# A change to a kernel

A Trainium2 kernel in raw Bass. Each change is traced through the code before it is run; then its result is given, and at the end why.

## The inputs

From the reference program:

~~~python
kernel_name = 'mk_cond_resid_d4_seqx_r4_10edf6'
~~~

The reference program's inputs, by name, type and shape:

~~~text
x: float32 [32, 64, 512]
itok_Bx257_0_4111: int32 [32, 257]
itok_B_37_3939: int32 [32]
itok_B_0_7: int32 [32]
itok_B_0_3: int32 [32]
itok_B_0_6: int32 [32]
L0_cond_Wq: float32 [512, 512]
L0_cond_Wk: float32 [256, 512]
L0_cond_Wv: float32 [256, 512]
L0_cond_Wo: float32 [512, 512]
L0_cond_q_norm_scale: float32 [64]
L0_cond_k_norm_scale: float32 [64]
L0_cond_k_blocks: float32 [4112, 4, 16, 64]
L0_cond_v_blocks: float32 [4112, 4, 16, 64]
L1_cond_weights: float32 [8, 64, 64]
L2_cond_W_base: float32 [512, 512]
L2_cond_Wt: float32 [512, 512]
L2_cond_A: float32 [4, 16, 512]
L2_cond_B_w: float32 [4, 512, 16]
L2_cond_Wp: float32 [512, 512]
L2_cond_scaling: float32 [4]
L3_cond_W: float32 [512, 512]
L3_cond_A: float32 [8, 16, 512]
L3_cond_Bm: float32 [8, 512, 16]
L3_cond_scalings: float32 [8]
~~~

## The kernel

This version passes the check below. Parts that the changes do not touch are left out, as marked.

~~~python
import concourse.bass as bass
from concourse import mybir
from contextlib import ExitStack
import numpy as np
NB, NT, D = 32, 64, 512
G, HD = 4, 64
BLOCK, WINDOW, NSLOT = 16, 256, 257
NPOOL = 16 * NSLOT
TILES = NB // 2
C = D // 128
WS = 21
NW = 5
WK = WS * BLOCK
CH = 3
KP = WK // CH
PAIRS = 2 * KP // BLOCK
SINGLES = KP // BLOCK
PAIR_W = 8 * (PAIRS - 1) + KP
SINGLE_W = 16 * (SINGLES - 1) + KP
NE2, NE3, RANK = 4, 8, 16
STAGES = 3
RING = 8
NONE = 4096
NEG = 1.0e30
_WIDTHS = [[("inv", 32), ("tpos", 1), ("wpos", 1), ("win", 1), ("toff", NW * BLOCK), ("code", 1)],
# ... lines 26 to 28 left out
CONST, NCONST = {}, [0, 0, 0]
# ... lines 30 to 35 left out
    def put(name, a):
        k, c, w = CONST[name]
        t[k][:a.shape[0], c:c + w] = a.reshape(a.shape[0], w)
# ... lines 39 to 66 left out
class Tile:
    def __init__(self, j, c, size=4):
        self.j, self.c, self.size = j, c, size
    def n(self, per, plus):
        return self.j * (self.size * per) + (per * self.c + plus)
    def part(self, u):
        return 2 * self.c + u
    def b(self, u, per, plus):
        return self.j * (2 * self.size * per) + (per * self.part(u) + plus)
    def ring(self, u, pieces):
        q, r = divmod(self.part(u), RING)
        return r, self.j * (16 * pieces) + 16 * pieces * (q + 1)
def after(eng, sem, value):
    if not isinstance(value, int) or value > 0:
        eng.wait_ge(sem, value)
def build(nc, xt, xtok, kvrows, wkv, wq, wo, qs, ks, w1, wb, wt, a2t, b2t, wpt, s2, w3, a3t, b3t, s3,
          table, kvl, picks, const, constf, constl, out):
    f32, i32, f16, f32r = mybir.dt.float32, mybir.dt.int32, mybir.dt.float16, mybir.dt.float32r
    ALU, ACT, AX = mybir.AluOpType, mybir.ActivationFunctionType, mybir.AxisListType.X
    ctx = ExitStack()
    with ctx:
        def sb(name, shape, dt=f32):
            return ctx.enter_context(nc.sbuf_tensor(name, shape, dt))
        def sem(name):
            return ctx.enter_context(nc.semaphore(name))
        newkv = nc.dram_tensor("newkv", [NB * NT, 2 * G * HD], f32).ap()
        newkv_t = newkv.rearrange("(n p) f -> n p f", p=128)
        cst = [sb("cst", [128, NCONST[0]]), sb("cst_few", [NB, NCONST[1]]), sb("cst_late", [128, NCONST[2]])]
        def con(name, rows=128):
            k, c, w = CONST[name]
            return cst[k][0:rows, c:c + w]
        ident = con("ident")
        w1_tab = nc.dram_tensor("w1_tab", [8, 64, 64], f32).ap()
        down2_tab = nc.dram_tensor("down2_tab", [NE2, 128, C, RANK], f32).ap()
        down3_tab = nc.dram_tensor("down3_tab", [NE3, 128, C, RANK], f32).ap()
        up2_tab = nc.dram_tensor("up2_tab", [NE3 * NE2 * RANK, 512], f32).ap()
        up3_tab = nc.dram_tensor("up3_tab", [NE3 * RANK, 512], f32).ap()
        wide = sb("wide", [128, 2, C, 512])
        wt_s, wpt_s = wide[:, 0], wide[:, 1]
# ... lines 106 to 136 left out
        xt_s = [sb("xt_s0", [128, C, 128])]
# ... lines 138 to 147 left out
        w1i = [sb(f"w1i{i}", [128, 128]) for i in range(2)]
        m23_s = [sb(f"m23_{w}", [128, C, 512], f32r) for w in ("hi", "lo")]
        wq_s = [sb(f"wq_{w}", [128, C, 512], f32r) for w in ("hi", "lo")]
        xq_s = [sb(f"xq_{w}", [128, C, 128], f32r) for w in ("hi", "lo")]
        wo_s = [sb(f"wo_{w}", [128, C, 512], f32r) for w in ("hi", "lo")]
        qt_s = sb("qt_s", [128, 512])
        early_ctx = ctx.enter_context(ExitStack())
        def early(name, shape, dt=f32):
            return early_ctx.enter_context(nc.sbuf_tensor(name, shape, dt))
        wkv_s = early("wkv_s", [128, C, 512])
        kvo = [early(f"kvo{i}", [128, 512]) for i in range(4)]
        costab["k"], sintab["k"] = early("kcos", [128, TILES, 64]), early("ksin", [128, TILES, 64])
        xq_first = early("xq_first", [128, C, 128])
        xt_s += [early(f"xt_s{i}", [128, C, 128]) for i in range(1, 4)]
        stage = [early(f"stage{i}", [128, 512]) for i in range(STAGES)]
        w1_s = early("w1_s", [64, 8, 64])
        setup_ctx = ctx.enter_context(ExitStack())
        def setup(name, shape, dt=f32):
            return setup_ctx.enter_context(nc.sbuf_tensor(name, shape, dt))
        ang = setup("ang", [128, TILES, 32])
# ... lines 168 to 178 left out
        setup_ctx.close()
        wb_s = early("wb_s", [128, C, 512])
        w3_s = early("w3_s", [128, C, 512])
        b3_s = early("b3_s", [128, 512])
        a3_s = early("a3_s", [128, C, 128])
        down2_s = early("down2_s", [128, NE2, C, RANK])
        down3_s = early("down3_s", [128, NE3, C, RANK])
        up2t_s = early("up2t_s", [128, C, 2, 64])
        up2_s = early("up2_s", [128, 512])
        cross = early("cross", [128, 64])
        cross_s = early("cross_s", [128, NE3, 64])
        a2_s = early("a2_s", [128, C, 64])
        b2_s = early("b2_s", [128, C, 64])
        early_ctx.close()
        windows_more = sb("windows_more", [128, 4 * CH * 512])
        kv_s = [w[0:KP, CH * 512 * i:CH * 512 * (i + 1)].rearrange("p (c n) -> p c n", c=CH)
                for w in (windows, windows_more) for i in range(4)]
        up_s = [sb(f"up_s{i}", [128, 512]) for i in range(NE3 // 2)]
        kt_s = [sb(f"kt_s{p}", [128, WK]) for p in range(2)]
        mask = [sb(f"mask{i}", [128, WK]) for i in range(2)]
        xtok_s = sb("xtok_s", [128, 512])
        down_sel = [sb(f"down_sel{i}", [128, C, 64]) for i in range(2)]
        pt_s = [sb(f"pt_s{i}", [KP, CH, 128]) for i in range(G)]
        up_sel = [sb(f"up_sel{i}", [128, 512]) for i in range(2)]
        ot_s = [sb(f"ot_{w}", [128, 4, 128], f32r) for w in ("hi", "lo")]
        x1 = sb("x1", [128, 512])
        x2t = sb("x2t", [128, C, 128])
        x2s = [sb(f"x2_{w}", [128, C, 128], f32r) for w in ("hi", "lo")]
        zm = sb("zm", [128, 128])
        xo = sb("xo", [128, 512])
        gb = [ctx.enter_context(nc.psum_tensor(f"gb{i}", [128, 512], f32)) for i in range(2)]
        sbk = [ctx.enter_context(nc.psum_tensor(f"sbk{i}", [128, 512], f32)) for i in range(2)]
        tb = [ctx.enter_context(nc.psum_tensor(f"tb{i}", [128, 512], f32)) for i in range(2)]
        ob = [ctx.enter_context(nc.psum_tensor(f"ob{i}", [128, 512], f32)) for i in range(2)]
        names = """l_const l_few l_late l_table l_kvc l_kv l_scale l_wt l_wpt l_wb l_w3 l_ab3 l_w1 l_scl l_picks
            set_dve blk_ready zeroed tab_ready sin_done slot_ready scale_ready qtab_ready
            blkd_ready blkrow_mm blkrow_ev covered same_ready rows0_ready rows1_ready later_ready lose_mm wcode_ready win_mm rows_ready
            idx_mm idx_ready down2_mm down2_ev down3_mm down3_ev up2t_mm up2t_ev up2_mm up2_ev cross_mm cross_ev cross_ready
            wb_ident w3_ident w1_ident m23_mm m23_hi m23_lo b3_scaled up_mm up_ev up_stored tabs_stored split_hi split_lo
            ka_mm k_sq k_copied k_ss k_ms k_rstd k_t2 k_n k_rot
            wo_begun q_mm q_sq q_ss q_ms q_rstd q_n q_t2 q_rot qt_mm qt_ready l_xq xq_hi xq_lo
            kt_mm kt_ev s_mm mask_band mask_ready negs_ready exp_done rinv_ready prob_ready
            pt_mm pt_ev pv_mm ot_hi ot_lo idx_copied
            wo_mm x1_ready l_xtok l1_mm x2_hi x2_lo x2_ready z_mm z_ready out_mm xo_ready stored""".split()
        S = {n: sem(n) for n in names}
        l_wkv = [sem(f"l_wkv{i}") for i in range(C)]
        l_stage = [sem(f"l_stage{i}") for i in range(STAGES)]
        l_xt = [sem(f"l_xt{i}") for i in range(4)]
        kv_stored = [sem(f"kv_stored{i}") for i in range(4)]
        kv_old = [sem(f"kv_old{i}") for i in range(RING)]
# ... lines 229 to 231 left out
        def wait_alone(eng, *waits):
            waits = [(sem, v if isinstance(v, int) else eng.snap(eng.to_reg(v)))
                     for sem, v in waits if not isinstance(v, int) or v > 0]
            if waits:
                eng.wait_ge(S["l_const"], 16)
                for sem, v in waits:
                    eng.wait_ge(sem, v)
        splits = [(w[0][:, c], w[1][:, c], src[:, c]) for w, src in ((wq_s, wq), (wo_s, wo)) for c in range(C)]
        HALF_A = TILES // 2
        def angle_table(eng, w, n):
            a, b = n // 2, n % 2
            tab, wave = ((costab, cosx), (costab, cosx), (sintab, nsinx), (sintab, sinx))[n]
            scale = nscale[w][:, 32 * (a ^ b):32 * (a ^ b) + 32].unsqueeze(1).to_broadcast([128, TILES, 32])
            return eng.tensor_tensor(tab[w][:, :, 32 * b:32 * b + 32], wave[:], scale, ALU.mult)
        @block.sync
        def _(sp):
            def load_xt(n, i):
                sp.dma_start(xt_s[i][:], xt[n]).then_inc(l_xt[i], 16)
            load_xt(0, 0)
            for c in range(C):
                sp.dma_start(wkv_s[:, c], wkv[:, c]).then_inc(l_wkv[c], 16)
            load_xt(1, 1)
            sp.wait_ge(l_wkv[2], 16)
            for i in range(2, 4):
                load_xt(i, i)
            for w, src in (("q", qs), ("k", ks)):
                sp.dma_start(nscale[w][:], src.partition_broadcast(128)).then_inc(S["l_scale"], 16)
            def store_kv(n):
                sp.wait_ge(S["k_rot"], n + 1)
                sp.dma_start(newkv_t[n], kvo[n % 4][:]).then_inc(kv_stored[n % 4], 16)
            pieces = [(w1_s[:], w1.rearrange("s a b -> a s b"), "l_w1")]
            pieces += [(wt_s[:, c], wt[:, c], "l_wt") for c in range(C)] + [(a2_s[:], a2t, "l_wt")]
            pieces += [(wpt_s[:, c], wpt[:, c], "l_wpt") for c in range(C)] + [(b2_s[:], b2t, "l_wpt")]
            late_pieces = [(w[:, c], src[:, c], name) for c in range(C) for w, src, name in ((wb_s, wb, "l_wb"), (w3_s, w3, "l_w3"))]
            late_pieces += [(a3_s[:], a3t, "l_ab3"), (b3_s[:], b3t, "l_ab3")]
            for n in range(TILES):
                if n < TILES - 4:
                    sp.wait_ge(S["ka_mm"], n + 1)
                    load_xt(n + 4, n % 4)
                if n >= 2:
                    store_kv(n - 2)
                if n == 0:
                    sp.dma_start(xq_first[:], xt[0]).then_inc(S["l_xq"], 16)
                if n == TILES - 3:
                    sp.wait_ge(S["ka_mm"], TILES - 3)
                    sp.dma_start(xt_s[0][:], xt[1]).then_inc(S["l_xq"], 16)
                i = n if n < STAGES else n - 4 if n - 4 >= STAGES else len(splits)
                if i < len(splits):
                    if i >= STAGES:
                        sp.wait_ge(S["split_lo"], i - STAGES + 1)
                    sp.dma_start(stage[i % STAGES][:], splits[i][2]).then_inc(l_stage[i % STAGES], 16)
                if n == HALF_A:
                    sp.wait_ge(S["qtab_ready"], 1)
                    sp.wait_ge(S["rows_ready"], 1)
                    sp.wait_ge(S["rows0_ready"], 1)
                    sp.wait_ge(S["later_ready"], 1)
                for dst, src, name in pieces[max(n - 1, 0):n] + late_pieces[2 * max(n - HALF_A, 0):2 * max(n - HALF_A + 1, 0)]:
                    sp.dma_start(dst, src).then_inc(S[name], 16)
            store_kv(TILES - 2)
# ... lines 291 to 297 left out
            def store_up_tables():
                for e in range(NE3 // 2):
                    sp.wait_ge(S["up_ev"], e + 1)
                    sp.dma_start(up2_tab[128 * e:128 * e + 128], up_s[e][:]).then_inc(S["up_stored"], 16)
                sp.wait_ge(S["up_stored"], 16 * NE3 // 2)
            def load_xq(n, before):
                after(sp, S["xq_lo"], before)
                sp.dma_start(xt_s[0][:], xt[n]).then_inc(S["l_xq"], 16)
            def load_picked(t, layer=True, up=True):
                i = t.c % 2
# ... lines 308 to 320 left out
            def store_out(n, ready):
                sp.wait_ge(S["xo_ready"], ready)
                sp.dma_start(out[n], xo[:]).then_inc(S["stored"], 16)
# ... lines 324 to 355 left out
        def _(pool):
# ... lines 357 to 360 left out
            def root(w, h, value):
                pool.wait_ge(S[w + "_ms"], value)
                nc.gpsimd.tensor_tensor(nr[w]["rstd"][:], nr[w]["ms"][:], half[:, 0:h], ALU.pow).then_inc(S[w + "_rstd"], 1)
            P = nc.gpsimd
# ... lines 365 to 373 left out
            def add_identity(w, loaded, done):
                pool.wait_ge(S[loaded[0]], loaded[1])
                for c in range(C):
                    d = w[:, c, 128 * c:128 * c + 128]
                    last = P.tensor_tensor(d, d, ident, ALU.add)
                last.then_inc(S[done], 1)
# ... lines 380 to 408 left out
            def copy_index(t, u, k):
                i = (t.part(u) + k) % RING
                n = t.b(u, 1, k)
                src = idx_all[:, n:n + 1, :] if isinstance(n, int) else idx_all[:, bass.ds(n, 1), :]
                nc.gpsimd.tensor_copy(idx_b[i][:], src.rearrange("p a k -> p (a k)")).then_inc(S["idx_copied"], 1)
            kvpairs = kvrows.rearrange("(n a) f -> n (a f)", a=2)
            def gather_pair(t, u, k):
                r, done = t.ring(u + k, 2)
                nc.gpsimd.indirect_dma_start(
                    kv_s[r][:, 0:2, :].rearrange("p a f -> p (a f)"), None, kvpairs,
                    bass.IndirectOffsetOnAxis(ap=idx_b[r][:, 0:1], axis=0),
                    bounds_check=NPOOL * BLOCK // 2 - 1, oob_is_err=False).then_inc(kv_old[r], 16)
            def gather_single(t, u, k):
                r, done = t.ring(u + k, 2)
                nc.gpsimd.indirect_dma_start(
                    kv_s[r][:, 2, :], None, kvrows, bass.IndirectOffsetOnAxis(ap=idx_b[r][:, CH:CH + 1], axis=0),
                    bounds_check=NPOOL * BLOCK - 1, oob_is_err=False).then_inc(kv_old[r], 16)
            def gather_new(t, u, k):
                r, done = t.ring(u + k, CH)
                for c in range(CH):
                    nc.gpsimd.indirect_dma_start(
                        kv_s[r][:, c, :], None, newkv, bass.IndirectOffsetOnAxis(ap=idx_b[r][:, (1, 2, 4)[c]:(1, 2, 4)[c] + 1], axis=0),
                        bounds_check=NB * NT - 1, oob_is_err=False).then_inc(kv_new[r], 16)
# ... lines 432 to 457 left out
            def lay_over(t, u, k):
                r, done = t.ring(u + k, 2)
                wait_alone(pool, (kv_old[r], done))
                gather_new(t, u, k)
# ... lines 462 to 501 left out
        def _(act):
# ... lines 503 to 506 left out
            act.dma_start(cst[1][:], constf).then_inc(S["l_few"], 16)
            for d, s in ((scl2[0:64], s2), (scl2[64:128], s2), (scl3[:], s3)):
                act.dma_start(d, s).then_inc(S["l_scl"], 16)
            act.dma_start(picks_s[:], picks).then_inc(S["l_picks"], 16)
            def key_copy(n):
                i = n % 4
                act.wait_ge(S["ka_mm"], n + 1)
                after(act, kv_stored[i], 16 * (n // 4))
                nc.scalar.activation(kvo[i][:], gb[n % 2][:], ACT.Copy).then_inc(S["k_copied"], 1)
            def key_square(n):
                after(act, S["k_ss"], n - 1)
                act.wait_ge(S["k_copied"], n + 1)
                nc.scalar.activation(nr["k"]["sq"][n % 2][:], kvo[n % 4][:, 0:256].rearrange("p (g d) -> p g d", g=G),
                                     ACT.Square).then_inc(S["k_sq"], 1)
            key_copy(0)
            key_copy(1)
            act.wait_ge(S["tab_ready"], 1)
            nc.scalar.activation(sinx[:], rest[:], ACT.Sin)
            nc.scalar.activation(nsinx[:], rest[:], ACT.Sin, scale=-1.0)
            nc.scalar.activation(cosx[:], turns[:], ACT.Sin).then_inc(S["sin_done"], 1)
            def square(n, bank):
                act.wait_ge(S["q_mm"], n)
                nc.scalar.activation(nr["q"]["sq"][0][:], bank[:].rearrange("p (h d) -> p h d", h=8),
                                     ACT.Square).then_inc(S["q_sq"], 1)
            def queries(n, used, bank):
                act.wait_ge(S["qt_mm"], n)
                after(act, S["s_mm"], used)
                nc.scalar.activation(qt_s[:], bank[:], ACT.Copy).then_inc(S["qt_ready"], 1)
            HW = WS * NB // 2
            def evac(dst, src, ready, done):
                act.wait_ge(S[ready], 1)
                nc.scalar.activation(dst, src, ACT.Copy).then_inc(S[done], 1)
            brow = blkrow[:].rearrange("p s b -> p (s b)")
            def split_high(i):
                act.wait_ge(l_stage[i % STAGES], 16 * (i // STAGES + 1))
                nc.scalar.activation(splits[i][0], stage[i % STAGES][:], ACT.Copy).then_inc(S["split_hi"], 1)
            def xq_high(count, src, ready):
                act.wait_ge(S["l_xq"], 16 * count if isinstance(count, int) else ready)
                after(act, S["q_mm"], count - 1)
                nc.scalar.activation(xq_s[0][:], src[:], ACT.Copy).then_inc(S["xq_hi"], 1)
            def m23_high(c, bank):
                act.wait_ge(S["m23_mm"], c + 1)
                nc.scalar.activation(m23_s[0][:, c], bank[:], ACT.Copy).then_inc(S["m23_hi"], 1)
            for i in range(2):
                evac(brow[:, HW * i:HW * i + HW], ob[i][0:NB, 0:HW], "blkrow_mm", "blkrow_ev")
            key_square(0)
            key_square(1)
            for n in range(2, TILES):
                key_copy(n)
                key_square(n)
                if n == 3:
                    xq_high(1, xq_first, 16)
                if 5 <= n < 5 + len(splits):
                    split_high(n - 5)
                if n == 11:
                    evac(idx_all[:], tb[0][0:KP, 0:(2 + CH) * NB].rearrange("p (k b) -> p b k", b=NB), "idx_mm", "idx_ready")
                    square(1, sbk[0])
                if n == 13:
                    evac(down2_s[:].rearrange("p e c r -> p c e r"),
                         ob[0][:, 0:256].rearrange("p (c e r) -> p c e r", c=C, e=NE2), "down2_mm", "down2_ev")
                    queries(1, 0, sbk[1])
                if n == 14:
                    evac(up2t_s[:], ob[1][:, 0:256].rearrange("p (c r) -> p c r", c=C).unsqueeze(2).to_broadcast([128, C, 2, 64]),
                         "up2t_mm", "up2t_ev")
            xq_high(2, xt_s[0], 32)
            for c in range(C):
                m23_high(c, (tb[0], tb[1], ob[0], ob[1])[c])
            def keys(t, u, k, parts=range(2)):
                for p in parts:
                    act.wait_ge(S["kt_mm"], t.b(u, 2, 2 * k + p + 1))
                    after(act, S["s_mm"], t.b(u, 4, 4 * (k - 1) + 2 * p + 2))
                    nc.scalar.activation(kt_s[p][:], tb[p][:, 0:WK], ACT.Copy).then_inc(S["kt_ev"], 1)
            def exps(t, u, k, g):
                i = (t.part(u) + k) % 2
                act.wait_ge(S["negs_ready"], t.b(u, 4, 4 * k + g + 1))
                after(act, S["pt_mm"], t.b(u, 4, 4 * (k - 2) + g + 1))
                nc.scalar.activation(prob[i][:, g, :], neg_s[:, g, :], ACT.Exp, bias=negmax[:, g:g + 1], scale=-1.0,
                                     accum_out=psum_p[i][:, g:g + 1]).then_inc(S["exp_done"], 1)
            def probs_t(t, u, g):
                act.wait_ge(S["pt_mm"], t.b(u, 4, g + 1))
                after(act, S["pv_mm"], t.b(u, 2, g // 2 - 1))
                nc.scalar.activation(pt_s[g][:], tb[g % 2][0:KP, 0:CH * 128].rearrange("p (c q) -> p c q", c=CH),
                                     ACT.Copy).then_inc(S["pt_ev"], 1)
            def attn_out(t, u):
                act.wait_ge(S["pv_mm"], t.b(u, 2, 2))
                after(act, S["wo_mm"], t.n(1, 0))
                nc.scalar.activation(ot_s[0][:, :, 64 * u:64 * u + 64],
                                     ob[u][:, 0:256].rearrange("p (k t) -> p k t", k=4), ACT.Copy).then_inc(S["ot_hi"], 1)
            def copy_bank(src, dst, ready, value, done):
                act.wait_ge(S[ready], value)
                nc.scalar.activation(dst, src, ACT.Copy).then_inc(S[done], 1)
            def layer1(t):
                copy_bank(gb[1][:].rearrange("p (c t) -> p c t", c=C), x2t[:], "l1_mm", t.n(1, 0), "x2_ready")
            def layer1_high(t):
                copy_bank(x2t[:], x2s[0][:], "x2_ready", t.n(1, 0), "x2_hi")
            def layer3(t):
                act.wait_ge(S["out_mm"], t.n(1, 0))
                act.wait_ge(S["stored"], t.n(16, 0))
                nc.scalar.activation(xo[:], gb[0][:], ACT.Copy).then_inc(S["xo_ready"], 1)
            def tile(t, first, last, more):
                if not first:
# ... lines 608 to 613 left out
                if first:
                    act.wait_ge(S["up2_mm"], 1)
                    act.wait_ge(S["l_scl"], 48)
                    nc.scalar.activation(up2_s[:], gb[1][:], ACT.Copy, scale=scl2[:]).then_inc(S["up2_ev"], 1)
                exps(t, 0, 1, 0)
                probs_t(t, 0, 2)
# ... lines 620 to 668 left out
        def _(dve):
            n_set = [0]
            def link(ins):
                n_set[0] += 1
                ins.then_inc(S["set_dve"], 1)
                dve.wait_ge(S["set_dve"], n_set[0])
            V = nc.vector
# ... lines 676 to 697 left out
            MAGIC = 1.5 * 2.0 ** 23
# ... lines 699 to 717 left out
            def norm_rotate(w, h, src, dst, tab, value, sq, gate=None, before=None, midway=None, between=None):
                def done(step):
                    return S[w + "_" + step]
                k = nr[w]
                dve.wait_ge(done("sq"), value)
                V.reduce_sum(k["ss"][:], k["sq"][sq][:], AX).then_inc(done("ss"), 1)
                dve.wait_ge(done("ss"), value)
                V.tensor_scalar(k["ms"][:], k["ss"][:], 1.0 / HD, 1e-6, ALU.mult, ALU.add).then_inc(done("ms"), 1)
                cos, sin = (x[w][:, tab:tab + 1, :] if isinstance(tab, int) else x[w][:, bass.ds(tab, 1), :] for x in (costab, sintab))
                if w == "k":
                    dve.wait_ge(S["k_copied"], value)
                if before:
                    before()
                V.tensor_tensor(k["t1"][:], src, cos.to_broadcast([128, h, 64]), ALU.mult)
                V.tensor_tensor(k["t2"][:, :, 0:32], src[:, :, 32:64], sin[:, :, 0:32].to_broadcast([128, h, 32]), ALU.mult)
                V.tensor_tensor(k["t2"][:, :, 32:64], src[:, :, 0:32], sin[:, :, 32:64].to_broadcast([128, h, 32]),
                                ALU.mult).then_inc(done("t2"), 1)
                if midway:
                    midway()
                dve.wait_ge(done("t2"), value)
                V.tensor_tensor(k["t1"][:], k["t1"][:], k["t2"][:], ALU.add).then_inc(done("n"), 1)
                if between:
                    between()
                if gate:
                    gate()
                dve.wait_ge(done("rstd"), value)
                dve.wait_ge(done("n"), value)
                V.tensor_tensor(dst, k["t1"][:], k["rstd"][:].unsqueeze(2).to_broadcast([128, h, 64]),
                                ALU.mult).then_inc(done("rot"), 1)
            def key_tile(n):
                k = kvo[n % 4][:, 0:256].rearrange("p (g d) -> p g d", g=G)
                norm_rotate("k", 4, k, k, n, n + 1, n % 2)
            def split_low(i):
                hi, lo, _ = splits[i]
                dve.wait_ge(S["split_hi"], i + 1)
                V.tensor_tensor(lo, stage[i % STAGES][:], hi.bitcast(f32), ALU.subtract).then_inc(S["split_lo"], 1)
            def split_xq(count, src):
                dve.wait_ge(S["xq_hi"], count)
                V.tensor_tensor(xq_s[1][:], src[:], xq_s[0][:].bitcast(f32), ALU.subtract).then_inc(S["xq_lo"], 1)
            def query_tile(t, plus, before, midway, between, bank):
                norm_rotate("q", 8, bank[:].rearrange("p (h d) -> p h d", h=8), qrot[:].rearrange("p (h d) -> p h d", h=8),
                            t.n(1, plus), t.n(1, plus + 1), 0, before=before, midway=midway, between=between,
                            gate=lambda: after(dve, S["qt_mm"], t.n(1, plus)))
            dve.wait_ge(S["blkrow_ev"], 2)
            brow = blkrow[:].rearrange("p s b -> p (s b)")
# ... lines 763 to 766 left out
            dve.wait_ge(S["same_ready"], 1)
            dve.wait_ge(S["l_few"], 16)
            V.tensor_tensor(later[:], same[:, :, (WS - NW) * NB:], con("order", NB).rearrange("p (j e) -> p j e", j=NW),
                            ALU.mult).then_inc(S["later_ready"], 1)
            key_tile(1)
            key_tile(2)
            dve.wait_ge(S["lose_mm"], 1)
            V.scalar_tensor_tensor(wcode[:], tb[0][0:NB, 0:NW * BLOCK], 0.0, code[:], ALU.is_equal, ALU.mult).then_inc(S["wcode_ready"], 1)
            key_tile(3)
            HW = WS * NB // 2
            dve.wait_ge(S["win_mm"], 1)
            for i in range(2):
                w = ob[i][0:BLOCK, 0:HW]
                link(V.tensor_scalar(none[:, HW * i:HW * i + HW], w, 0.0, float(NONE), ALU.is_equal, ALU.mult))
                last = V.scalar_tensor_tensor(fresh_rows[:, HW * i:HW * i + HW], w, -1.0, none[:, HW * i:HW * i + HW], ALU.add, ALU.add)
            last.then_inc(S["rows_ready"], 1)
            key_tile(4)
            split_xq(1, xq_first)
            for n in range(5, 12):
                key_tile(n)
                if n - 5 < len(splits):
                    split_low(n - 5)
            dve.wait_ge(S["qtab_ready"], 1)
            query_tile(Tile(0, 0), 0, None, None, None, sbk[0])
            for n in range(12, TILES):
                key_tile(n)
                if n - 5 < len(splits):
                    split_low(n - 5)
            link(V.tensor_scalar(start[:], k0f[:], -16.0, con("wpos"), ALU.mult, ALU.add))
            link(V.scalar_tensor_tensor(start[:], r0f[:], 1.0, start[:], ALU.add, ALU.max))
            V.scalar_tensor_tensor(band[:], r0f[:], float(WINDOW), start[:], ALU.add, ALU.add)
            link(V.tensor_scalar(start[:], start[:], -1.0, 0.25, ALU.mult, ALU.add))
            link(V.scalar_tensor_tensor(limit[:], r0f[:], WINDOW + 0.25, start[:], ALU.add, ALU.mult))
            def m23_low(c, bank):
                dve.wait_ge(S["m23_hi"], c + 1)
                V.tensor_tensor(m23_s[1][:, c], bank[:], m23_s[0][:, c].bitcast(f32), ALU.subtract).then_inc(S["m23_lo"], 1)
            split_xq(2, xt_s[0])
            for c in range(C):
                m23_low(c, (tb[0], tb[1], ob[0], ob[1])[c])
            def make_mask(t, u, k):
                m = mask[(t.part(u) + k) % 2]
                n = t.b(u, 1, k)
                col = (lambda a: a[:, n:n + 1]) if isinstance(n, int) else (lambda a: a[:, bass.ds(n, 1)])
                V.scalar_tensor_tensor(m[:], con("diff"), col(band), con("diff"), ALU.subtract, ALU.mult).then_inc(S["mask_band"], 1)
                dve.wait_ge(S["mask_band"], t.b(u, 1, k + 1))
                V.tensor_scalar(m[:], m[:], col(limit), -NEG, ALU.is_gt, ALU.mult).then_inc(S["mask_ready"], 1)
            def scores(t, u, k, heads=range(G)):
                dve.wait_ge(S["mask_ready"], t.b(u, 1, k + 1))
                for g in heads:
                    wait_alone(dve, (S["s_mm"], t.b(u, 4, 4 * k + g + 1)),
                               (S["exp_done"], t.b(u, 4, 4 * (k - 1) + g + 1)))
                    V.tensor_tensor_reduce(out=neg_s[:, g, :], in0=sbk[g % 2][:, 0:WK], in1=mask[(t.part(u) + k) % 2][:],
                                           scale=-1.0 / 16, scalar=3.0e38, op0=ALU.add, op1=ALU.min,
                                           accum_out=negmax[:, g:g + 1]).then_inc(S["negs_ready"], 1)
            def inverse(t, u, k, p):
                i = (t.part(u) + k) % 2
                dve.wait_ge(S["exp_done"], t.b(u, 4, 4 * k + 2 * p + 2))
                V.reciprocal(rinv[i][:, 2 * p:2 * p + 2], psum_p[i][:, 2 * p:2 * p + 2]).then_inc(S["rinv_ready"], 1)
            def norm(t, u, k, heads):
                i = (t.part(u) + k) % 2
                dve.wait_ge(S["rinv_ready"], t.b(u, 2, 2 * k + heads[0] // 2 + 1))
                for g in heads:
                    V.tensor_scalar(prob[i][:, g, :], prob[i][:, g, :], rinv[i][:, g:g + 1], None, ALU.mult).then_inc(S["prob_ready"], 1)
            def attn_residual(t):
                dve.wait_ge(S["wo_mm"], t.n(1, 0))
                dve.wait_ge(S["l_xtok"], t.n(16, 0))
                V.tensor_tensor(x1[:], gb[1][:], xtok_s[:], ALU.add).then_inc(S["x1_ready"], 1)
            def split_x2(t):
                dve.wait_ge(S["x2_hi"], t.n(1, 0))
                V.tensor_tensor(x2s[1][:], x2t[:], x2s[0][:].bitcast(f32), ALU.subtract).then_inc(S["x2_lo"], 1)
            def split_attn(t, u):
                dve.wait_ge(S["ot_hi"], t.b(u, 1, 1))
                V.tensor_tensor(ot_s[1][:, :, 64 * u:64 * u + 64], ob[u][:, 0:256].rearrange("p (k t) -> p k t", k=4),
                                ot_s[0][:, :, 64 * u:64 * u + 64].bitcast(f32), ALU.subtract).then_inc(S["ot_lo"], 1)
            def own_ranks(t):
                dve.wait_ge(S["z_mm"], t.n(1, 0))
                V.tensor_tensor(zm[:], ob[1][:, 0:128], con("same_u"), ALU.mult).then_inc(S["z_ready"], 1)
# ... lines 844 to 853 left out
                def before():
                    scores(t, 0, 1, (0, 1))
                def midway():
                    inverse(t, 0, 1, 0)
                    norm(t, 0, 1, (0, 1))
                def between():
                    if first:
                        carry(0)
                        carry(1)
# ... lines 863 to 887 left out
            def carry(e):
                dve.wait_ge(S["up2_ev"], 1)
                dve.wait_ge(S["up_mm"], e + 1)
                V.scalar_tensor_tensor(up_s[e][:], (gb[1], ob[1], gb[0], ob[1])[e][:], scl2[:], up2_s[:],
                                       ALU.mult, ALU.add).then_inc(S["up_ev"], 1)
# ... lines 893 to 909 left out
        def _(pe):
            mm = nc.tensor.matmul
            def dense(bank, lhs, rhs, more=None):
                for c in range(C):
                    last = mm(bank, lhs(c), rhs(c), start=(c == 0), stop=(c == C - 1 and more is None))
                return last
            def dense3(bank, lhs, rhs, low, more=False, begun=None):
                for c in range(C):
                    for b in range(2):
                        last = mm(bank, lhs(0, c), rhs(b, c), start=(c == 0 and b == 0), stop=False)
                        if begun and c == 0 and b == 0:
                            last.then_inc(begun, 1)
                pe.wait_ge(*low)
                for c in range(C):
                    last = mm(bank, lhs(1, c), rhs(0, c), start=False, stop=(c == C - 1 and not more))
                return last
            INDEX_PART = 2
            def lay_index(part):
                if part == 0:
                    pe.wait_ge(S["rows0_ready"], 1)
                    pe.wait_ge(S["rows1_ready"], 1)
                for n in range(INDEX_PART * part, min(INDEX_PART * (part + 1), WS)):
                    if n < PAIRS:
                        begin = 8 * (PAIRS - 1 - n)
                        last = mm(tb[0][0:KP, 0:CH * NB], con("pair", BLOCK)[:, begin:begin + KP],
                                  pair_rows[:, n].rearrange("p k b -> p (k b)"), start=(n == 0), stop=(n == PAIRS - 1))
                    else:
                        begin = 16 * (WS - 1 - n)
                        last = mm(tb[0][0:KP, CH * NB:(CH + 2) * NB], con("single", BLOCK)[:, begin:begin + KP],
                                  single_rows[:, n - PAIRS].rearrange("p k b -> p (k b)"), start=(n == PAIRS), stop=(n == WS - 1))
                    if n == WS - 1:
                        last.then_inc(S["idx_mm"], 1)
            def key_tile(n, index_from=None):
                r = n % 4
                pe.wait_ge(l_xt[r], 16 * (n // 4) + 16)
                after(pe, S["k_copied"], n - 1)
                for c in range(C):
                    last = mm(gb[n % 2][:], xt_s[r][:, c, :], wkv_s[:, c, :], start=(c == 0), stop=(c == C - 1))
                    if c == C - 1:
                        last.then_inc(S["ka_mm"], 1)
                    if index_from is not None:
                        lay_index(index_from + c)
            def queries(count, bank):
                pe.wait_ge(S["xq_hi"], count)
                dense3(bank[:], lambda p, c: xq_s[p][:, c, :], lambda p, c: wq_s[p][:, c, :],
                       (S["xq_lo"], count)).then_inc(S["q_mm"], 1)
            def queries_t(n, bank):
                pe.wait_ge(S["q_rot"], n)
                o = bank[:].rearrange("p (a v q t) -> p a q v t", a=2, v=2, q=2)
                for k in range(4):
                    last = nc.tensor.transpose(o[:, k // 2, k % 2], qrot[:, 128 * k:128 * k + 128], ident)
                last.then_inc(S["qt_mm"], 1)
            pe.wait_ge(l_xt[0], 16)
            for c in range(C):
                pe.wait_ge(l_wkv[c], 16)
                last = mm(gb[0][:], xt_s[0][:, c, :], wkv_s[:, c, :], start=(c == 0), stop=(c == C - 1))
            last.then_inc(S["ka_mm"], 1)
            key_tile(1)
            HW = WS * NB // 2
# ... lines 969 to 998 left out
            def narrow(bank, width, lhs, rhs, ks=range(C)):
                for k in ks:
                    for c in range(C):
                        last = mm(bank[:, width * k:width * k + width], lhs(c, k), rhs(c), start=(c == 0), stop=(c == C - 1))
                return last
# ... lines 1004 to 1008 left out
            key_tile(14)
            pe.wait_ge(S["l_wpt"], 16 * (C + 1))
            narrow(ob[1], 64, lambda c, k: wpt_s[:, c, 128 * k:128 * k + 128], lambda c: b2_s[:, c, :]).then_inc(S["up2t_mm"], 1)
            key_tile(15)
            pe.wait_ge(S["wb_ident"], 1)
# ... lines 1014 to 1036 left out
            def keys_t(t, u, k):
                r, done = t.ring(u + k, CH)
                pe.wait_ge(kv_new[r], done)
                for p in range(2):
                    after(pe, S["pt_ev"], t.b(u, 4, 4 * (k - 2) + 3 + p))
                    for c in range(CH):
                        last = nc.tensor.transpose(tb[p][:, KP * c:KP * c + KP], kv_s[r][:, c, 128 * p:128 * p + 128],
                                                   ident[0:KP, 0:KP])
                    last.then_inc(S["kt_mm"], 1)
            def scores(t, u, k, heads):
                if (t.part(u) + k) % 2 == 0 and heads[0] == 0:
                    pe.wait_ge(S["qt_ready"], t.n(1, (u + k) // 2 + 1))
                for g in heads:
                    p, h = g // 2, g % 2
                    if h == 0:
                        pe.wait_ge(S["kt_ev"], t.b(u, 2, 2 * k + p + 1))
                    after(pe, S["negs_ready"], t.b(u, 4, 4 * k + g - 1))
                    v = (u + k) % 2
                    half_rows = slice(64 * h, 64 * h + 64)
                    mm(sbk[h][:, 0:WK], qt_s[half_rows, 256 * p + 128 * v:256 * p + 128 * v + 128], kt_s[p][half_rows, :],
                       start=True, stop=True).then_inc(S["s_mm"], 1)
            def probs_t(t, u, g, last_batch):
                i = t.part(u) % 2
                if g >= 2:
                    pe.wait_ge(S["pt_ev"], t.b(u, 4, g - 1))
                elif last_batch:
                    pe.wait_ge(S["pt_ev"], t.b(u, 4, g - 1))
                else:
                    pe.wait_ge(S["kt_ev"], t.b(u, 2, 2 + g + 1))
                pe.wait_ge(S["prob_ready"], t.b(u, 4, g + 1))
                for c in range(CH):
                    last = nc.tensor.transpose(tb[g % 2][0:KP, 128 * c:128 * c + 128], prob[i][:, g, KP * c:KP * c + KP], ident)
                last.then_inc(S["pt_mm"], 1)
            def values(t, u, p):
                r, _ = t.ring(u, CH)
                pe.wait_ge(S["pt_ev"], t.b(u, 4, 2 * p + 2))
                after(pe, S["ot_lo"], t.b(u, 1, -1))
                for c in range(CH):
                    for h in range(2):
                        g = 2 * p + h
                        last = mm(ob[u][64 * h:64 * h + 64, 128 * p:128 * p + 128], kv_s[r][:, c, 256 + 64 * g:320 + 64 * g],
                                  pt_s[g][:, c, :], start=(c == 0), stop=(c == CH - 1))
                last.then_inc(S["pv_mm"], 1)
            def project(t, more=True):
                pe.wait_ge(S["qt_ready"], t.n(1, 1) if more else TILES)
                pe.wait_ge(S["ot_hi"], t.b(0, 1, 0))
                dense3(gb[1][:], lambda p, c: ot_s[p][:, c, :], lambda p, c: wo_s[p][:, c, :],
                       (S["ot_lo"], t.b(0, 1, 0)), begun=S["wo_begun"]).then_inc(S["wo_mm"], 1)
            def picked(t, w, each):
                count = (each * (t.n(1, -1) // 2 + 1) if isinstance(t.j, int)
                         else t.j * (t.size // 2 * each) + each * ((t.c - 1) // 2 + 1))
                pe.wait_ge(l_pick[w][(t.c + 1) % 2], count)
            def layer1(t):
                pe.wait_ge(S["x1_ready"], t.n(1, 0))
                picked(t, "w1", 32)
                for c in range(C):
                    last = mm(gb[1][:, 128 * c:128 * c + 128], x1[:, 128 * c:128 * c + 128], w1i[(t.c + 1) % 2][:], start=True, stop=True)
                last.then_inc(S["l1_mm"], 1)
            def ranks(t):
                pe.wait_ge(S["x2_ready"], t.n(1, 0))
                picked(t, "down", 64)
                for c in range(C // 2):
                    for h in range(2):
                        k = C // 2 * h + c
                        last = mm(ob[1][64 * h:64 * h + 64, 0:128], down_sel[(t.c + 1) % 2][:, k], x2t[:, k, :],
                                  start=(c == 0), stop=(c == C // 2 - 1))
                last.then_inc(S["z_mm"], 1)
            def layer3(t, queries_in_bank):
                if queries_in_bank:
                    pe.wait_ge(S["q_t2"], t.n(1, 2))
                pe.wait_ge(S["x2_hi"], t.n(1, 0))
                dense3(gb[0][:], lambda p, c: x2s[p][:, c, :], lambda p, c: m23_s[p][:, c, :],
                       (S["x2_lo"], t.n(1, 0)), more=True)
            def layer3_ranks(t):
                pe.wait_ge(S["z_ready"], t.n(1, 0))
                picked(t, "up", 128)
                mm(gb[0][:], zm[:], up_sel[(t.c + 1) % 2][:], start=False, stop=True).then_inc(S["out_mm"], 1)
            def tile(t, first, last):
                if not first:
# ... lines 1116 to 1164 left out
            keys_t(t0, 0, 0)
            pe.wait_ge(S["k_copied"], TILES - 1)
            pe.wait_ge(S["l_ab3"], 32)
            narrow(gb[0], 128, lambda c, k: wb_s[:, c, 128 * k:128 * k + 128], lambda c: a3_s[:, c, :], range(2))
# ... lines 1169 to 1171 left out
            scores(t0, 0, 0, (2, 3))
            pe.wait_ge(S["k_copied"], TILES)
            dense(gb[1][:], lambda c: up2t_s[:, c, :, :].rearrange("p a r -> p (a r)"),
                  lambda c: w3_s[:, c, :]).then_inc(S["up2_mm"], 1)
# ... lines 1176 to 1192 left out
def kernel(x, itok_Bx257_0_4111, itok_B_37_3939, itok_B_0_7, itok_B_0_3, itok_B_0_6,
# ... lines 1194 to 1198 left out
    def chunks(a):
        a = np.asarray(a)
        return np.ascontiguousarray(a.reshape(-1, 128, a.shape[1]).transpose(1, 0, 2))
# ... lines 1202 to 1219 left out
        b2t=chunks(np.asarray(L2_cond_B_w).transpose(1, 0, 2).reshape(D, NE2 * RANK)),
        wpt=chunks(np.asarray(L2_cond_Wp).T),
# ... lines 1222 to 1233 left out
    args = {n: nc.dram_tensor(n + "_dram", a.shape, mybir.dt.from_np(a.dtype), kind="ExternalInput").ap()
            for n, a in arrays.items()}
    out = nc.dram_tensor("out_dram", (TILES, 128, D), mybir.dt.float32, kind="ExternalOutput").ap()
# ... lines 1237 to 1240 left out
~~~

## The check

Each version is built for the chip and then run in the instruction-level simulator with its race detector on. The run must end, and the outputs must be finite and agree with the reference within bounds. A version can fail by a data race, a semaphore race, a deadlock, NaN or inf, wrong values, a read of memory that it has not written, or a refusal by the build. The simulator fills memory that was never written with NaN and refuses most reads of bytes that still belong to an earlier tile.

## Change 1, to the kernel above

~~~diff
--- before.py
+++ after.py
@@ -155,6 +155,7 @@
         def early(name, shape, dt=f32):
             return early_ctx.enter_context(nc.sbuf_tensor(name, shape, dt))
         wkv_s = early("wkv_s", [128, C, 512])
+        xk_s = [[early(f"xk_{w}{i}", [128, C, 128], f32r) for w in ("hi", "lo")] for i in range(2)]
         kvo = [early(f"kvo{i}", [128, 512]) for i in range(4)]
         costab["k"], sintab["k"] = early("kcos", [128, TILES, 64]), early("ksin", [128, TILES, 64])
         xq_first = early("xq_first", [128, C, 128])
@@ -188,7 +189,7 @@
         cross = early("cross", [128, 64])
         cross_s = early("cross_s", [128, NE3, 64])
         a2_s = early("a2_s", [128, C, 64])
-        b2_s = early("b2_s", [128, C, 64])
+        b2_s = xq_first[:].rearrange("p c n -> p (c n)")[:, 0:C * 64].rearrange("p (c r) -> p c r", c=C)
         early_ctx.close()
         windows_more = sb("windows_more", [128, 4 * CH * 512])
         kv_s = [w[0:KP, CH * 512 * i:CH * 512 * (i + 1)].rearrange("p (c n) -> p c n", c=CH)
@@ -215,7 +216,7 @@
             blkd_ready blkrow_mm blkrow_ev covered same_ready rows0_ready rows1_ready later_ready lose_mm wcode_ready win_mm rows_ready
             idx_mm idx_ready down2_mm down2_ev down3_mm down3_ev up2t_mm up2t_ev up2_mm up2_ev cross_mm cross_ev cross_ready
             wb_ident w3_ident w1_ident m23_mm m23_hi m23_lo b3_scaled up_mm up_ev up_stored tabs_stored split_hi split_lo
-            ka_mm k_sq k_copied k_ss k_ms k_rstd k_t2 k_n k_rot
+            wkv_hi wkv_lo xk_hi xk_lo ka_mm k_sq k_copied k_ss k_ms k_rstd k_t2 k_n k_rot
             wo_begun q_mm q_sq q_ss q_ms q_rstd q_n q_t2 q_rot qt_mm qt_ready l_xq xq_hi xq_lo
             kt_mm kt_ev s_mm mask_band mask_ready negs_ready exp_done rinv_ready prob_ready
             pt_mm pt_ev pv_mm ot_hi ot_lo idx_copied
@@ -238,6 +239,7 @@
                     eng.wait_ge(sem, v)
         splits = [(w[0][:, c], w[1][:, c], src[:, c]) for w, src in ((wq_s, wq), (wo_s, wo)) for c in range(C)]
         HALF_A = TILES // 2
+        SPLIT_A = TILES // 2
         def angle_table(eng, w, n):
             a, b = n // 2, n % 2
             tab, wave = ((costab, cosx), (costab, cosx), (sintab, nsinx), (sintab, sinx))[n]
@@ -261,19 +263,22 @@
                 sp.dma_start(newkv_t[n], kvo[n % 4][:]).then_inc(kv_stored[n % 4], 16)
             pieces = [(w1_s[:], w1.rearrange("s a b -> a s b"), "l_w1")]
             pieces += [(wt_s[:, c], wt[:, c], "l_wt") for c in range(C)] + [(a2_s[:], a2t, "l_wt")]
-            pieces += [(wpt_s[:, c], wpt[:, c], "l_wpt") for c in range(C)] + [(b2_s[:], b2t, "l_wpt")]
+            pieces += [(wpt_s[:, c], wpt[:, c], "l_wpt") for c in range(C)] + [(b2_s, b2t, "l_wpt")]
             late_pieces = [(w[:, c], src[:, c], name) for c in range(C) for w, src, name in ((wb_s, wb, "l_wb"), (w3_s, w3, "l_w3"))]
             late_pieces += [(a3_s[:], a3t, "l_ab3"), (b3_s[:], b3t, "l_ab3")]
             for n in range(TILES):
                 if n < TILES - 4:
-                    sp.wait_ge(S["ka_mm"], n + 1)
+                    if n >= SPLIT_A:
+                        sp.wait_ge(S["xk_lo"], n - SPLIT_A + 1)
+                    else:
+                        sp.wait_ge(S["ka_mm"], n + 1)
                     load_xt(n + 4, n % 4)
                 if n >= 2:
                     store_kv(n - 2)
                 if n == 0:
                     sp.dma_start(xq_first[:], xt[0]).then_inc(S["l_xq"], 16)
                 if n == TILES - 3:
-                    sp.wait_ge(S["ka_mm"], TILES - 3)
+                    sp.wait_ge(S["xk_lo"], TILES - 3 - SPLIT_A)
                     sp.dma_start(xt_s[0][:], xt[1]).then_inc(S["l_xq"], 16)
                 i = n if n < STAGES else n - 4 if n - 4 >= STAGES else len(splits)
                 if i < len(splits):
@@ -513,6 +518,10 @@
                 act.wait_ge(S["ka_mm"], n + 1)
                 after(act, kv_stored[i], 16 * (n // 4))
                 nc.scalar.activation(kvo[i][:], gb[n % 2][:], ACT.Copy).then_inc(S["k_copied"], 1)
+            def xk_high(n):
+                act.wait_ge(l_xt[n % 4], 16 * (n // 4) + 16)
+                after(act, S["ka_mm"], n - 1 if n >= SPLIT_A + 2 else 0)
+                nc.scalar.activation(xk_s[n % 2][0][:], xt_s[n % 4][:], ACT.Copy).then_inc(S["xk_hi"], 1)
             def key_square(n):
                 after(act, S["k_ss"], n - 1)
                 act.wait_ge(S["k_copied"], n + 1)
@@ -553,7 +562,11 @@
             key_square(1)
             for n in range(2, TILES):
                 key_copy(n)
+                if n >= SPLIT_A - 2 and n + 2 < TILES:
+                    xk_high(n + 2)
                 key_square(n)
+                if 2 <= n < 2 + C:
+                    nc.scalar.activation(m23_s[0][:, n - 2], wkv_s[:, n - 2], ACT.Copy).then_inc(S["wkv_hi"], 1)
                 if n == 3:
                     xq_high(1, xq_first, 16)
                 if 5 <= n < 5 + len(splits):
@@ -747,6 +760,13 @@
             def key_tile(n):
                 k = kvo[n % 4][:, 0:256].rearrange("p (g d) -> p g d", g=G)
                 norm_rotate("k", 4, k, k, n, n + 1, n % 2)
+            def wkv_low(c):
+                dve.wait_ge(S["wkv_hi"], c + 1)
+                V.tensor_tensor(m23_s[1][:, c], wkv_s[:, c], m23_s[0][:, c].bitcast(f32), ALU.subtract).then_inc(S["wkv_lo"], 1)
+            def xk_low(n):
+                hi, lo = xk_s[n % 2]
+                dve.wait_ge(S["xk_hi"], n - SPLIT_A + 1)
+                V.tensor_tensor(lo[:], xt_s[n % 4][:], hi[:].bitcast(f32), ALU.subtract).then_inc(S["xk_lo"], 1)
             def split_low(i):
                 hi, lo, _ = splits[i]
                 dve.wait_ge(S["split_hi"], i + 1)
@@ -773,6 +793,7 @@
             dve.wait_ge(S["lose_mm"], 1)
             V.scalar_tensor_tensor(wcode[:], tb[0][0:NB, 0:NW * BLOCK], 0.0, code[:], ALU.is_equal, ALU.mult).then_inc(S["wcode_ready"], 1)
             key_tile(3)
+            wkv_low(0)
             HW = WS * NB // 2
             dve.wait_ge(S["win_mm"], 1)
             for i in range(2):
@@ -782,14 +803,22 @@
             last.then_inc(S["rows_ready"], 1)
             key_tile(4)
             split_xq(1, xq_first)
+            wkv_low(1)
             for n in range(5, 12):
                 key_tile(n)
+                if n == 5:
+                    wkv_low(2)
+                    wkv_low(3)
+                if n >= SPLIT_A - 2:
+                    xk_low(n + 2)
                 if n - 5 < len(splits):
                     split_low(n - 5)
             dve.wait_ge(S["qtab_ready"], 1)
             query_tile(Tile(0, 0), 0, None, None, None, sbk[0])
             for n in range(12, TILES):
                 key_tile(n)
+                if n + 2 < TILES:
+                    xk_low(n + 2)
                 if n - 5 < len(splits):
                     split_low(n - 5)
             link(V.tensor_scalar(start[:], k0f[:], -16.0, con("wpos"), ALU.mult, ALU.add))
@@ -941,14 +970,25 @@
                         last.then_inc(S["idx_mm"], 1)
             def key_tile(n, index_from=None):
                 r = n % 4
-                pe.wait_ge(l_xt[r], 16 * (n // 4) + 16)
                 after(pe, S["k_copied"], n - 1)
+                if n < SPLIT_A:
+                    pe.wait_ge(l_xt[r], 16 * (n // 4) + 16)
+                    for c in range(C):
+                        last = mm(gb[n % 2][:], xt_s[r][:, c, :], wkv_s[:, c, :], start=(c == 0), stop=(c == C - 1))
+                    last.then_inc(S["ka_mm"], 1)
+                    return
+                hi, lo = xk_s[n % 2]
+                pe.wait_ge(S["xk_hi"], n - SPLIT_A + 1)
+                pe.wait_ge(S["wkv_lo"], C)
                 for c in range(C):
-                    last = mm(gb[n % 2][:], xt_s[r][:, c, :], wkv_s[:, c, :], start=(c == 0), stop=(c == C - 1))
-                    if c == C - 1:
-                        last.then_inc(S["ka_mm"], 1)
+                    for b in range(2):
+                        mm(gb[n % 2][:], hi[:, c, :], m23_s[b][:, c, :], start=(c == 0 and b == 0), stop=False)
                     if index_from is not None:
                         lay_index(index_from + c)
+                pe.wait_ge(S["xk_lo"], n - SPLIT_A + 1)
+                for c in range(C):
+                    last = mm(gb[n % 2][:], lo[:, c, :], m23_s[0][:, c, :], start=False, stop=(c == C - 1))
+                last.then_inc(S["ka_mm"], 1)
             def queries(count, bank):
                 pe.wait_ge(S["xq_hi"], count)
                 dense3(bank[:], lambda p, c: xq_s[p][:, c, :], lambda p, c: wq_s[p][:, c, :],
~~~

### Trace

1. The diff, hunk by hunk.
 - `xk_s`: four f32r tensors of 2 KiB per partition, placed after `wkv_s` in the early region.
 - `b2_s` becomes a 1 KiB view of `xq_first`.
 - Semaphores `wkv_hi wkv_lo xk_hi xk_lo` and the constant `SPLIT_A` = 8 are added.
 - Sync: the `load_xt` gate becomes `xk_lo` for n >= 8, and the second xq load is gated on `xk_lo` 5.
 - ACT: `xk_high` is added, and `wkv_s` is copied into `m23_s[0]` at n = 2..5.
 - DVE: `wkv_low` and `xk_low` are added.
 - PE: `key_tile` for n >= 8 runs three f32r products into `gb[n % 2]`; for n < 8 it returns without `lay_index`.

2. Operands. `hi`, `lo` and `m23_s` are all f32r, so each new matmul has both operands of one type, as in `dense3`. The low parts subtract `hi.bitcast(f32)` and write f32r to SBUF, in the form `split_low` uses. Each output is 512 fp32, one bank. The start flag stands only on c == 0, b == 0, and the stop on the last low product. The sum is hi·hi + hi·lo + lo·hi, so only lo·lo is dropped.

3. Does `m23_s` hold wkv before tile 8? ACT writes chunk 0 at n = 2, after `key_copy(2)` waited `ka_mm` 3. PE had waited on every `l_wkv[c]` by tile 0, so the source has landed. DVE makes the lows after key tiles 3, 4 and 5 (two of them), reaching `wkv_lo` 4. PE waits for `C` = 4, which also implies all four highs.

4. Is wkv still needed in `m23_s` when `m23_high` overwrites it? ACT waits `m23_mm` c+1. PE's printed order is `key_tile(15)`, then the wait on `wb_ident`, then left-out lines that fit the m23 products. The Trainium skill's TensorE page states that matmuls complete in program order, so `m23_mm` follows the last wkv read if it is raised there. `m23_low` follows `m23_hi`.

5. xk buffers by hand.
 - n = 8: ACT at loop 6 waits `l_xt[0]` 48. Sync issues that load at n = 4 after `ka_mm` 5. DVE writes the low at its n = 6, giving `xk_lo` 1, and PE waits `xk_hi` 1 and `xk_lo` 1.
 - n = 10: ACT waits `ka_mm` 9, so tile 8 has finished with `xk_s[0]`. DVE's low write waits `xk_hi` 3, which carries that order.
 - n = 15: ACT at loop 13 waits `l_xt[3]` 64, loaded at sync n = 11 behind `xk_lo` 4. DVE makes the low in its n = 13, and PE waits 8 and 8. The counts run 1..8 without a gap.

6. Is `xt_s` reloaded too soon? At sync n = 8, `xk_lo` 1 means tile 8 was read by DVE, and by ACT before it. PE no longer reads that copy. At n = 13, `xk_lo` 5 is tile 12, the last one in slot 0, so the xq load is ordered.

7. Could the new waits form a cycle? DVE's `xk_low(14)` comes after `query_tile`. PE tile 14 needs it, while tile 13 needs only `xk_low(13)`, issued before the query. ACT's `square(1)` at n = 11 already needed `q_mm` before `key_copy(12)`, so the queries cannot stand behind a tile that needs `k_copied` 13. Sync n = 11 needs DVE n = 9. ACT n = 13 issues `xk_high(15)` before `queries`. Every edge points backward.

8. `lay_index` is dropped for n < 8. If a left-out call gave `index_from` below tile 8, index parts would vanish. Eleven parts need three tiles and ACT consumes `idx_mm` at n = 11, so tiles 8 to 10 fit, but the calls are not printed. The index group is in `tb[0]` while the key group is open in `gb`, so no zero region is shared.

9. `b2_s` over `xq_first`. Its piece has index 10, issued at sync n = 11 after `xk_lo` 4. On the in-order DVE queue, `xk_low(11)` follows `split_xq(1, xq_first)`, and that waited for ACT's read. PE reads b2 after `l_wpt` 80. All readers of the old bytes are closed off.

10. The late layout is added up in bytes from the early base, taking the allocations as a stack. `wkv_s` 0, `xk_s` 8192, `kvo` 16384, k tables 24576, `xq_first` 32768, `xt_s1..3` 34816, `stage` 40960, `w1_s` 47104, `wb_s` 49152, `w3_s` 57344. Late: `windows_more` 0, `up_s` 24576, `kt_s` 32768, `mask` 35456, `xtok_s` 38144, `down_sel` 40192, `pt_s` 42240, `up_sel` 48384.

11. New overlays.
 - `up_s` on the k tables: DVE reads and writes the tables, and writes `up_s`.
 - `kt_s` on b2 and `xt_s1`: ACT writes after `kt_mm`, behind the PE reads and behind tile 13's `xk_lo`.
 - `mask` on `xt_s1`, `xt_s2`: DVE writes after its waits on `k_n`, which cover its own reads, and its waits on `xk_hi` order ACT's.
 - `xtok_s` and `down_sel` on `xt_s` and `stage`: sync's `store_kv(14)` waits `k_rot` 15, which follows `xk_low(15)` and `split_low(7)`.

12. Two overlays lean on unseen lines. `windows_more` slot 7 (18432 to 24576) held k tables and now holds `kvo[1..3]`; the gathers' first gate in the pool is left out. `pt_s[3]` (46848 to 48384) meets `w1_s`, whose store to `w1_tab` is left out as well; its bytes were formerly reused by `xtok_s` and `down_sel`. Nothing printed shows either one unordered.

13. Space: the early peak grows by 7 KiB. The tensors in the left-out lines prevent a total.

14. Weighing. The forecast is a pass. The riskiest printed access is ACT and DVE refilling `xk_s`, closed by `after(act, S["ka_mm"], n - 1 ...)` and by DVE's wait on `xk_hi`. If the forecast is wrong, the likeliest failure is a race on a shifted early buffer, `kvo` under slot 7 or `w1_s` under `pt_s[3]`; after that, lack of space.

Verdict before the run: it passes the check (chance of passing: 66 in 100).

### Result

The version failed with a data race.

~~~text
RaceCondition: Single-core race (core 0)
WRITE(pt_s3) without proper synchronization with prior op READ(w1_s) that updates tabs_stored to 16, but this WRITE only waited on tabs_stored >= 0. The prior op is SDMA packets on HWDGE queue of SP (qSPDynamicHW) engines 0,1,2,3,4,5,6,7,8,9,10,11,12,13,14,15 (#69 on engine 0).
Prior Instruction I-161 :  SP DMACopy wait:S[w1_ident]>=1 out=[dt.float32@w1_tab_set:[[64, 64], [4096, 8], [1, 64]]] in=[dt.float32@w1_s_set:[[512, 64], [64, 8], [1, 64]]] queue=qSPDynamicHW mode=Copy oob_is_err=True cce_op=AluOpType.bypass single_packet=False ant_dge_precooked=False  update:S[tabs_stored]+=16
Current Instruction I-2292 : ACT Activation wait:S[pt_mm]>=4 out=[dt.float32@pt_s3_set:[[384, 112], [1, 384]]] in=[dt.float32@tb1_set:[[512, 112], [1, 384]], 0, 1, 0] func=ActivationFunctionType.Copy  update:S[pt_ev]++1
~~~

## Trying a fix

Steps 12 and 14 named this overlay: I-2292 writes `pt_s3` with only `pt_mm` 4 behind it, while I-161 reads `w1_s` until `tabs_stored` 16. Allocating `xk_s` after `w1_s` restores the passing overlays of `w1_s` and also of `kvo`, without guessing the semaphore's total.

~~~diff
--- before.py
+++ after.py
@@ -156,5 +156,4 @@
             return early_ctx.enter_context(nc.sbuf_tensor(name, shape, dt))
         wkv_s = early("wkv_s", [128, C, 512])
-        xk_s = [[early(f"xk_{w}{i}", [128, C, 128], f32r) for w in ("hi", "lo")] for i in range(2)]
         kvo = [early(f"kvo{i}", [128, 512]) for i in range(4)]
         costab["k"], sintab["k"] = early("kcos", [128, TILES, 64]), early("ksin", [128, TILES, 64])
@@ -163,4 +162,5 @@
         stage = [early(f"stage{i}", [128, 512]) for i in range(STAGES)]
         w1_s = early("w1_s", [64, 8, 64])
+        xk_s = [[early(f"xk_{w}{i}", [128, C, 128], f32r) for w in ("hi", "lo")] for i in range(2)]
         setup_ctx = ctx.enter_context(ExitStack())
         def setup(name, shape, dt=f32):
~~~

`w1_s` returns to 38912, under `xtok_s` and `down_sel`, and the total is unchanged. `xk_s` now lies under `down_sel`, `pt_s` and `up_sel`. `store_kv(14)` follows tile 14, the last user of `xk_s[0]`; `pt_mm` and the `up_stored` chain follow tile 15. Later buffers stay shifted over `wb_s` and `w3_s`, where their printed writers follow the PE reads. Hidden index calls and left-out gates remain the risk, so a pass is likely but not certain. Chance of passing: 77 in 100.

The patched version passed the check.

The run confirms that the data race is gone and shows no second fault; the patched version was not run on a chip. Moving `xk_s` cures the fault by taking `w1_s` out from under `pt_s[3]`. It adds no wait and gives up no part of the change. The forecast's orders for `down_sel` and `up_sel` rest partly on left-out load lines. The shift of `wb_s` and `w3_s` stays, and no run tested the new `xk_s` overlays alone.

## Why change 1 failed

The Trainium skill's DMA page gives the rule: only the full completion increment shows that a DMA is done. Before the change `pt_s[3]` lay over `wb_s`; PE reads those bytes, and `pt_mm` likely orders ACT behind it. The missing order is real on a chip. Whether this early read could still be in flight at the first attention tile is not settled (not run).

The trace in hindsight. Step 12 went wrong. It found the overlap and then let it go with "Nothing printed shows either one unordered". An order was assumed where one had to be found. The printed writer waits `act.wait_ge(S["pt_mm"], t.b(u, 4, g + 1))`, and `pt_mm` follows PE's waits on `prob_ready` and `pt_ev` or `kt_ev`. None of these names the completion of the table store, while the list of semaphores has `tabs_stored` beside `up_stored`. Step 14 ranked this pair among the likeliest failures, yet forecast a pass.

Step 11 was also incomplete. Among others it left out `pt_s` over `stage`, `up_sel` (48384 to 52480) over the tail of `w1_s`, and slots 5 and 6 of `windows_more` (6144 to 18432) over `xk_s` and `kvo[0]`. The loads of `up_sel` and the first gate of the gathers are not printed, so the count in step 12, two overlays that lean on unseen lines, was too low. The other pair of step 12, `kvo[1..3]` under slot 7, is absent from the patched version, where the k tables lie there again; the message does not report it.

To carry over. When a tensor is inserted in the middle of a stacked region that is later reused, recompute which late tensor covers each shifted buffer. For each pair, find what orders the last accesses of the old buffer before the new writer. If such an access is a DMA and the writer is a compute engine, look for a wait on the DMA's full completion count that reaches the writer, directly or through another engine's wait. If the writer is a DMA too, its queue orders its write after an earlier read only within one ring, and orders nothing across engines: look for such a wait there too.
